# A change to a kernel

A Trainium2 kernel in raw Bass. Each change is traced through the code before it is run; then its result is given, and at the end why.

## The inputs

From the reference program:

~~~python
kernel_name = 'mk_sandwich_d1_jaxref_r8_345f2d'
~~~

The reference program's inputs, by name, type and shape:

~~~text
L0_attn_x: float32 [4, 256, 256]
L0_attn_norm_w: float32 [256]
L0_attn_in_proj_w: float32 [1024, 256]
L0_attn_conv_w: float32 [512, 1, 4]
L0_attn_conv_b: float32 [512]
L0_attn_x_proj_w: float32 [33, 512]
L0_attn_dt_w: float32 [512, 1]
L0_attn_dt_b: float32 [512]
L0_attn_A_log: float32 [512, 16]
L0_attn_D_param: float32 [512]
L0_attn_out_proj_w: float32 [256, 512]
L0_ffn_router_weight: float32 [32, 256]
L0_ffn_e_bias: float32 [32]
L0_ffn_Wg: float32 [32, 176, 256]
L0_ffn_Wu: float32 [32, 176, 256]
L0_ffn_Wd: float32 [32, 256, 176]
L0_ffn_sWg: float32 [352, 256]
L0_ffn_sWu: float32 [352, 256]
L0_ffn_sWd: float32 [256, 352]
~~~

## The kernel

This version passes the check below. Parts that the changes do not touch are left out, as marked.

~~~python
# ... lines 1 to 3 stand in the diff
from concourse import mybir
ALU = mybir.AluOpType
ACT = mybir.ActivationFunctionType
AX = mybir.AxisListType
F32 = mybir.dt.float32
F32R = mybir.dt.float32r
BF16 = mybir.dt.bfloat16
P = 128
BATCH, SEQ, D = 4, 256, 256
TOK = BATCH * SEQ
NT = TOK // P
HALF = 512
NH = TOK // HALF
TPH = NT // NH
KD = D // P
# ... lines 19 to 22 left out
NX = 2 * NS + 1
EPS = 1e-5
E, I, SI = 32, 176, 352
NG, TKG, TOPK = 8, 4, 8
GE = E // NG
SCALE = 2.5
NBS = (SI + P - 1) // P
NBE = E * I // P
assert NBE * P == E * I
NB = NBS + NBE
WB = 2 * KD * P + D
RING = 3
assert NBS == RING
# ... lines 36 to 45 stand in the diff
WARM0, WARM1, WARM2, WARM3 = 6, 8, 5, 6
MARK, NO_SCORE = -3.0e38, 3.0e38
OFF_NW = 0
OFF_CONV = OFF_NW + KD
OFF_CB = OFF_CONV + NQ * KC
OFF_XP = OFF_CB + NQ
OFF_DTW = OFF_XP + NQ * NX
OFF_DTB = OFF_DTW + NQ
OFF_AL = OFF_DTB + NQ
# ... lines 55 to 61 stand in the diff
        def sem(name):
            return ctx.enter_context(nc.semaphore(name))
        x_sb = sb("x_sb", [P, NT, D])
        x1 = sb("x1", [P, NT, D])
        wout = sb("wout", [P, NQ, D])
        par = sb("par", [P, NPAR])
        idn = sb("idn", [P, P])
        eb = sb("eb", [P, E])
        stats = sb("stats", [P, NT, 6])
        mv = sb("mv", [P, NT, 2])
        sd = sb("sd", [P, NT])
        rstd = sb("rstd", [P, NT])
        dv = sb("dv", [P, NT, 2])
        sdv = sb("sdv", [P, NT, 2])
        rdv = sb("rdv", [P, NT, 2])
        a_sb = sb("a_sb", [P, NQ * NS])
        xc = sb("xc", [P, NQ, TOK])
        sz = sb("sz", [P, NQ, TOK])
        ddiag = sb("ddiag", [P, NQ, P])
        selrow = sb("selrow", [NX, P])
        selc = sb("selc", [3 * 2 * NS, NS, P], BF16)
        with ExitStack() as early:
            def sbe(name, shape, dt=F32):
                return early.enter_context(nc.sbuf_tensor(name, shape, dt))
            xn = sbe("xn", [P, NT, D])
            cacc = sbe("cacc", [P, 2, TOK])
            win = sbe("win", [P, KD, 2 * DI])
            gap = 2 * NS // 4 * TOK - (NT * D + 2 * TOK + KD * 2 * DI)
            sbe("gap", [P, gap])
            xnh = sbe("xnh", [P, KD, TOK], F32R)
            xnl = sbe("xnl", [P, KD, TOK], F32R)
            winh = sbe("winh", [P, KD, 2 * DI], F32R)
            winl = sbe("winl", [P, KD, 2 * DI], F32R)
        with ExitStack() as scanning:
            def sbs(name, shape, dt=F32):
                return scanning.enter_context(nc.sbuf_tensor(name, shape, dt))
            bbc = sbs("bbc", [P, NS, TOK])
            xs = sbs("xs", [NX, TOK])
            xdt = sbs("xdt", [P, TOK])
            c3 = sbs("c3", [3 * 2 * NS, TOK], BF16)
            sp_abs = sbs("sp_abs", [P, TOK])
            sp_exp = sbs("sp_exp", [P, TOK])
            sp_w = sbs("sp_w", [P, TOK])
            sp_relu = sbs("sp_relu", [P, TOK])
            dt = sbs("dt", [P, 2, TOK])
            dtu = sbs("dtu", [P, 2, TOK])
            dbu = sbs("dbu", [P, 4, TOK])
            with ExitStack() as splitting:
                cmid = splitting.enter_context(nc.sbuf_tensor("cmid", [2 * NS, TOK], BF16))
                cres = splitting.enter_context(nc.sbuf_tensor("cres", [2 * NS, 2, TOK], F32))
            hs = sbs("hs", [P, 4, TOK])
# ... lines 113 to 129 stand in the diff
        hbuf = sb("hbuf", [P, 2, HALF])
        hh = sb("hh", [P, 2, HALF], F32R)
        hl = sb("hl", [P, 2, HALF], F32R)
        sfc = rt[:, 9, :]
# ... lines 134 to 139 stand in the diff
        s_id = sem("ident_loaded")
# ... lines 141 to 147 stand in the diff
        dve_step = sem("dve_step")
        s_var = sem("variance_ready")
        s_sd = sem("deviation_ready")
        s_x1 = sem("x1_ready")
        s_xn = sem("xn_ready")
        s_tp = sem("transposed")
        s_xnh = sem("xn_high_ready")
# ... lines 155 to 190 left out
        s_tp2 = sem("xf_transposed")
        s_lg = sem("logits_done")
        s_sc = sem("scores_ready")
        s_cmb = sem("combine_ready")
        s_cT = sem("combine_transposed")
        s_rwh = sem("router_weights_high_ready")
        s_rwl = sem("router_weights_low_ready")
# ... lines 198 to 207 stand in the diff
        s_h = sem("h_ready")
        s_hh = sem("h_high_ready")
        s_hl = sem("h_low_ready")
        s_wld = [sem(f"expert_weights_loaded{k}") for k in range(RING)]
        s_wh = sem("w_high_ready")
        s_wl = sem("w_low_ready")
        s_acc = sem("sums_copied")
# ... lines 215 to 220 left out
        def _(sp):
            xt = x.rearrange("b s d -> (b s) d").rearrange("(t p) d -> p t d", p=P)
            def load_x(g):
                sp.dma_start(x_sb[:, g * TPH:(g + 1) * TPH, :], xt[:, g * TPH:(g + 1) * TPH, :]).then_inc(s_x[g], 16)
            def load_w_in(g):
                sp.dma_start(win[:, :, g * DI:(g + 1) * DI], w_in[:, :, g * DI:(g + 1) * DI]).then_inc(s_win[g], 16)
            load_x(0)
            sp.dma_start(idn[:], ident_d).then_inc(s_id, 16)
            sp.dma_start(par[:], params).then_inc(s_par, 16)
# ... lines 230 to 232 left out
            sp.dma_start(selrow[:], sel_row_d).then_inc(s_sel, 16)
            sp.dma_start(selc[:], sel_c_d).then_inc(s_sel, 16)
            sp.dma_start(wout[:], w_out).then_inc(s_wout, 16)
            sp.dma_start(eb[:], e_bias.rearrange("(a e) -> a e", a=1).to_broadcast([P, E])).then_inc(s_wout, 16)
            sp.wait_ge(s_xs, 1)
            sp.dma_start(b_scratch, xs[0:NS, :]).then_inc(s_bw, 16)
            sp.wait_ge(s_bw, 16)
            sp.wait_ge(s_winl, 2)
            for k in range(4):
                if k:
                    sp.wait_ge(s_bbc, 16 * k)
                if k == 2:
                    sp.wait_ge(s_inp, 2 * NQ)
# ... lines 246 to 261 stand in the diff
                sp.dma_start(ot[:, g * TPH:(g + 1) * TPH, :], xn2[:, g * TPH:(g + 1) * TPH, :]).then_inc(s_out, 16)
            sp.wait_ge(s_out, 16 * NH)
        @block.tensor
        def _(pe):
            def keep_warm(n, bank, moving, cols):
                for _ in range(n):
                    nc.tensor.matmul(ps[:, bank, 0:cols], idn[:], moving, start=True, stop=True)
            pe.wait_ge(s_id, 16)
            keep_warm(WARM0, 7, idn[:], P)
            for g in range(NH):
                if g:
                    keep_warm(WARM1, 7, idn[:], P)
                for t in range(g * TPH, (g + 1) * TPH):
                    pe.wait_ge(s_xn, t + 1)
                    for k in range(KD):
                        mm = nc.tensor.transpose(ps[:, 2 * g + k, (t % TPH) * P:(t % TPH + 1) * P],
                                                 xn[:, t, k * P:(k + 1) * P], idn[:])
                mm.then_inc(s_tp, 1)
            keep_warm(WARM1, 7, idn[:], P)
            def in_proj(j):
                slot = IN_SLOT[j]
                rows = slice(j * P, (j + 1) * P)
                for h in range(NH):
                    if j == 0:
                        pe.wait_ge(s_xnl, KD * (h + 1))
                    cols = slice(h * HALF, (h + 1) * HALF)
                    for k in range(KD):
                        for n, (w, r) in enumerate(((winh, xnh), (winh, xnl), (winl, xnh))):
                            mm = nc.tensor.matmul(ps[:, 2 * slot + h, :], w[:, k, rows], r[:, k, cols],
                                                  start=(k == 0 and n == 0), stop=(k == KD - 1 and n == 2))
                mm.then_inc(s_inp, 1)
            def x_proj(j):
                pe.wait_ge(s_xc, j + 1)
                for h in range(NH):
                    mm = nc.tensor.matmul(ps[0:NX, 2 + h, :], par[:, OFF_XP + j * NX:OFF_XP + (j + 1) * NX],
                                          xc[:, j, h * HALF:(h + 1) * HALF], start=(j == 0), stop=(j == NQ - 1))
                mm.then_inc(s_xp, 1)
# ... lines 299 to 314 left out
            for h in range(NH):
                mm = nc.tensor.matmul(ps[:, 2 + h, :], selrow[:], xs[:, h * HALF:(h + 1) * HALF], start=True, stop=True)
            mm.then_inc(s_dtb, 1)
# ... lines 318 to 320 left out
            def c_bcast(n, wait):
                pe.wait_ge(*wait)
                for h in range(NH):
                    lhs = selc[:, n, :] if not in_loop(n) else selc[:, bass.ds(n, 1), :].rearrange("p a b -> p (a b)")
                    mm = nc.tensor.matmul(ps[:, 4 + h, :], lhs, c3[:, h * HALF:(h + 1) * HALF], start=True, stop=True)
                mm.then_inc(s_cb, 1)
            def y_skip(q, piece):
                cols = bass.ds(piece * QUARTER, QUARTER) if in_loop(piece) else slice(piece * QUARTER, (piece + 1) * QUARTER)
                nc.tensor.matmul(pair(3)[:, cols], ddiag[:, q, :], xc[:, q, cols], start=False, stop=False,
                                 skip_group_check=True)
            def y_add(slot, wait, first=False, last=False):
                pe.wait_ge(*wait)
                for h in range(NH):
                    mm = nc.tensor.matmul(ps[:, 6 + h, :], idn[:], hs[:, slot, h * HALF:(h + 1) * HALF],
                                          start=first, stop=last, skip_group_check=True)
                mm.then_inc(s_y, 1)
            pe.wait_ge(s_z, NQ)
            for q in range(NQ):
                for k in range(4):
                    u = NS * q + k
                    c_bcast(k, (s_hc, u) if u else (s_c3, 1))
                    if u == 0:
                        keep_warm(WARM2, 7, xc[:, 0, 0:HALF], HALF)
                    if k == 1 and q:
                        pe.wait_ge(s_yz, q)
                    if u:
                        y_add((k - 1) % 4, (s_hc, u), first=(k == 1), last=(k == 0))
# ... lines 348 to 351 left out
                with pe.Fori(1, 4) as j:
# ... lines 353 to 357 left out
            def out_proj(t, blocks):
                for q in blocks:
                    mm = nc.tensor.matmul(ps[:, t, 0:D], sz[:, q, t * P:(t + 1) * P], wout[:, q, :],
                                          start=(q == 0), stop=(q == NQ - 1))
                return mm
            def y_add_half(h):
                pe.wait_ge(s_hc, NS * NQ + h)
                nc.tensor.matmul(ps[:, 6 + h, :], idn[:], hs[:, 3, h * HALF:(h + 1) * HALF], start=False, stop=True,
# ... lines 366 to 372 left out
            for t in range(1, TPH):
                out_proj(t, range(NQ)).then_inc(s_o, 1)
            y_add_half(1)
            out_proj(TPH, range(NQ - 1))
            pe.wait_ge(s_yz, NQ + 1)
            out_proj(TPH, [NQ - 1]).then_inc(s_o, 1)
            for t in range(TPH + 1, NT):
                out_proj(t, range(NQ)).then_inc(s_o, 1)
            def transpose_xf(g):
                for t in range(g * TPH, (g + 1) * TPH):
                    pe.wait_ge(s_xf, t + 1)
                    for k in range(KD):
                        mm = nc.tensor.transpose(ps[:, 2 * k + g, (t % TPH) * P:(t % TPH + 1) * P],
                                                 xn2[:, t, k * P:(k + 1) * P], idn[:])
                mm.then_inc(s_tp2, 1)
            def logits(h):
                pe.wait_ge(s_xl, KD * (h + 1))
                pe.wait_ge(s_rwl, 1)
                cols = slice(h * HALF, (h + 1) * HALF)
                for k in range(KD):
                    for n, (w, r) in enumerate(((rwh, xfh), (rwh, xfl), (rwl, xfh))):
                        mm = nc.tensor.matmul(ps[0:E, LOGIT_BANK[h], :], w[:, k, :], r[:, k, cols],
                                              start=(k == 0 and n == 0), stop=(k == KD - 1 and n == 2))
                mm.then_inc(s_lg, 1)
# ... lines 397 to 419 stand in the diff
                    pe.wait_ge(s_sg, step - 1)
                for k in range(KD):
# ... lines 422 to 437 stand in the diff
                    mm = three(ps[:, 2 * dblk + half, :], slice(2 * KD * P + dblk * P, 2 * KD * P + (dblk + 1) * P),
                               hh[:, par2, :], hl[:, par2, :], slot, first, last)
                mm.then_inc(s_d, 1)
            def shared_down(i):
                down(i // NBS, i % 2, i % NBS, i + 1, i % NBS == 0, False)
            transpose_xf(0)
            keep_warm(WARM3, 1, idn[:], P)
            pe.wait_ge(s_xl, KD)
            for i in range(LEAD):
# ... lines 447 to 453 stand in the diff
                    transpose_xf(1)
                if i == NBS:
# ... lines 456 to 472 stand in the diff
                    bank, col = SUM_PLACE[t]
                    for k in range(KD):
                        mm = nc.tensor.transpose(ps[:, bank, col + k * P:col + (k + 1) * P],
# ... lines 476 to 491 stand in the diff
        @block.scalar
        def _(act):
            def deviations_x(g):
                ts = slice(g * TPH, (g + 1) * TPH)
                act.wait_ge(s_var, g + 1)
                nc.scalar.activation(sdv[:, ts, :], dv[:, ts, :], ACT.Sqrt).then_inc(s_sd, 1)
            def w_in_high(g):
                act.wait_ge(s_win[g], 16)
                nc.scalar.copy(winh[:, :, g * DI:(g + 1) * DI], win[:, :, g * DI:(g + 1) * DI]).then_inc(s_winh, 1)
            def xn_high(g):
                act.wait_ge(s_tp, g + 1)
                for k in range(KD):
                    nc.scalar.activation(xnh[:, k, g * HALF:(g + 1) * HALF], ps[:, 2 * g + k, :], ACT.Copy,
# ... lines 505 to 512 left out
            def first_tap(j):
                slot = IN_SLOT[j]
# ... lines 515 to 517 left out
                nc.scalar.activation(cacc[:, j % 2, :], pair(slot), ACT.Identity,
# ... lines 519 to 556 left out
            nc.scalar.copy(xs[:], ps[0:NX, 2:4, :].rearrange("p a b -> p (a b)")).then_inc(s_xs, 1)
# ... lines 558 to 561 left out
            nc.scalar.copy(xdt[:], pair(1)).then_inc(s_xdt, 1)
# ... lines 563 to 565 left out
            def decay(q, n, slot, wait):
                act.wait_ge(*wait)
                dst = pair(slot).rearrange("p (b s) -> p b s", b=BATCH)[:, :, 1:SEQ]
                src = dt[:, q % 2, :].rearrange("p (b s) -> p b s", b=BATCH)[:, :, 1:SEQ]
                sc = a_sb[:, bass.ds(n + NS * q, 1)] if in_loop(n) else a_sb[:, NS * q + n:NS * q + n + 1]
                nc.scalar.activation(dst, src, ACT.Exp, scale=sc).then_inc(s_da, 1)
# ... lines 572 to 574 left out
            for q in range(NQ):
# ... lines 576 to 581 left out
                with act.Fori(1, 4) as j:
                    for k in range(4):
                        decay(q, 4 * j + k, k % 2, (s_scan, 4 * j + (NS * q + k - 1)))
            def w_high(slot, wait_load, wait_down):
                act.wait_ge(s_wld[slot], wait_load)
                if wait_down is not None:
                    act.wait_ge(s_d, wait_down)
                nc.scalar.copy(wh[:, slot, :], wraw[:, slot, :]).then_inc(s_wh, 1)
            def deviation(g, s_v, s_dev):
                ts = slice(g * TPH, (g + 1) * TPH)
                act.wait_ge(s_v, g + 1)
                nc.scalar.activation(sd[:, ts], mv[:, ts, 1], ACT.Sqrt).then_inc(s_dev, 1)
            def x_high(g):
                act.wait_ge(s_tp2, g + 1)
                for k in range(KD):
                    nc.scalar.copy(xfh[:, k, g * HALF:(g + 1) * HALF], ps[:, 2 * k + g, :]).then_inc(s_xh, 1)
            def silu_gate(par2, step, first=False):
                act.wait_ge(s_g, step + 1)
                if not first:
                    act.wait_ge(s_h, step - 1)
                nc.scalar.activation(sg[:, par2, :], ps[:, GATE_BANK[par2], :], ACT.Silu).then_inc(s_sg, 1)
            def h_high(par2, step, first=False):
                act.wait_ge(s_h, step + 1)
                if not first:
                    act.wait_ge(s_d, step - 1)
                nc.scalar.copy(hh[:, par2, :], hbuf[:, par2, :]).then_inc(s_hh, 1)
            for b in range(NBS):
                w_high(b, 16, None)
            nc.scalar.copy(rwh[:], par[:, OFF_RW:OFF_RW + KD * E].rearrange("p (k e) -> p k e", k=KD)).then_inc(s_rwh, 1)
# ... lines 611 to 614 left out
            for i in range(LEAD):
# ... lines 616 to 618 left out
                if i == LEAD - 1:
                    w_high(0, 32, NBS + 1)
                if i == NBS - 1:
                    x_high(1)
                h_high(i % 2, i, i < 2)
                if i == NBS - 1:
                    for h in range(NH):
# ... lines 626 to 634 stand in the diff
                    h_high(0, 2 * RING * m + 2 * s)
                    if s + 1 < RING:
                        w_high(s + 1, 16 * m + 16, 2 * RING * m + (2 * (s + 1) - 3))
                    else:
                        w_high(0, 16 * m + 32, 2 * RING * m + (2 * RING - 3))
                    silu_gate(1, 2 * RING * m + (2 * s + 1))
                    h_high(1, 2 * RING * m + (2 * s + 1))
            w_high((NB - 1) % RING, 16 * ((NB - 1) // RING + 1), 2 * (NB - 1) - 3)
            for i in range(2 * TAIL):
                silu_gate(i % 2, 2 * (NB - TAIL) + i)
                h_high(i % 2, 2 * (NB - TAIL) + i)
                if i == TAIL:
                    act.wait_ge(s_d, 2 * NB - TAIL)
                    for k in range(KD):
                        nc.scalar.copy(xc[:, k, 0:HALF], ps[:, 2 * k, :]).then_inc(s_acc, 1)
            deviation(0, s_var4, s_sd4)
            act.wait_ge(s_d, 2 * NB)
            for k in range(KD):
                nc.scalar.copy(xc[:, k, HALF:TOK], ps[:, 2 * k + 1, :]).then_inc(s_acc, 1)
            deviation(1, s_var4, s_sd4)
        @block.gpsimd
        def _(pool):
            for g in range(2):
                rows = slice(g * DI, (g + 1) * DI)
                pool.wait_ge(s_winh, g + 1)
                nc.gpsimd.tensor_tensor(winl[:, :, rows], win[:, :, rows], winh[:, :, rows].bitcast(F32),
                                        ALU.subtract).then_inc(s_winl, 1)
            for t in range(NT):
                pool.wait_ge(s_xn, t + 1)
                nc.gpsimd.tensor_scalar(x1[:, t, :], x_sb[:, t, :], mv[:, t, 0:1], rdv[:, t, 0:1], ALU.subtract,
                                        ALU.mult).then_inc(s_x1, 1)
            def make_dtu(q):
# ... lines 667 to 669 left out
                nc.gpsimd.tensor_tensor(dtu[:, q % 2, :], dt[:, q % 2, :], xc[:, q, :], ALU.mult).then_inc(s_dtu, 1)
            def dbu_unit(q, n, slot, wait):
                if wait is not None:
                    pool.wait_ge(*wait)
                src = bbc[:, bass.ds(n, 1), :].rearrange("p a b -> p (a b)") if in_loop(n) else bbc[:, n, :]
                nc.gpsimd.tensor_tensor(dbu[:, slot, :], dtu[:, q % 2, :], src, ALU.mult).then_inc(s_dbu, 1)
            for q in range(NQ):
# ... lines 677 to 682 left out
                with pool.Fori(1, 4) as j:
# ... lines 684 to 689 left out
            def w_low_pool(slot, b):
                pool.wait_ge(s_wh, b + 1)
                nc.gpsimd.tensor_tensor(wl[:, slot, :], wraw[:, slot, :], wh[:, slot, :].bitcast(F32),
                                        ALU.subtract).then_inc(s_wl, 1)
            for b in range(NBS):
                w_low_pool(b, b)
            pool.wait_ge(s_rwh, 1)
            nc.gpsimd.tensor_tensor(rwl[:], par[:, OFF_RW:OFF_RW + KD * E].rearrange("p (k e) -> p k e", k=KD),
                                    rwh[:].bitcast(F32), ALU.subtract).then_inc(s_rwl, 1)
            def low(par2, step, first):
                pool.wait_ge(s_hh, step + 1)
                if not first:
                    pool.wait_ge(s_d, step - 1)
                nc.gpsimd.tensor_tensor(hl[:, par2, :], hbuf[:, par2, :], hh[:, par2, :].bitcast(F32),
                                        ALU.subtract).then_inc(s_hl, 1)
            for i in range(LEAD):
                if i == LEAD - 1:
                    w_low_pool(0, NBS)
                low(i % 2, i, i < 2)
            with pool.Fori(1, NB // RING) as m:
                for i in range(2 * RING):
                    low(i % 2, 2 * RING * m + i, False)
            for i in range(2 * (NB - TAIL), 2 * NB):
                low(i % 2, i, False)
        @block.vector
        def _(dve):
            count = [0]
            def after(ins):
                count[0] += 1
                ins.then_inc(dve_step, 1)
                dve.wait_ge(dve_step, count[0])
            def moments(src, g, s_ready):
                for t in range(g * TPH, (g + 1) * TPH):
                    last = nc.vector.bn_stats(stats[:, t, :], src(t))
                after(last)
                for t in range(g * TPH, (g + 1) * TPH):
                    last = nc.vector.bn_aggr(mv[:, t, :], stats[:, t, :])
                after(last)
                ts = slice(g * TPH, (g + 1) * TPH)
# ... lines 729 to 735 left out
            def both_norms(g):
# ... lines 737 to 745 left out
                nc.vector.scalar_tensor_tensor(out=dv[:, ts, 1], in0=dv[:, ts, 0], scalar=EPS, in1=mv[:, ts, 1],
                                               op0=ALU.mult, op1=ALU.add).then_inc(s_var, 1)
                dve.wait_ge(s_sd, g + 1)
                after(nc.vector.reciprocal(rdv[:, ts, :], sdv[:, ts, :]))
                for t in range(g * TPH, (g + 1) * TPH):
                    nc.vector.tensor_scalar(xn[:, t, :], x_sb[:, t, :], mv[:, t, 0:1], rdv[:, t, 1:2], ALU.subtract,
                                            ALU.mult).then_inc(s_xn, 1)
            def xn_low(g):
                dve.wait_ge(s_par, 16)
                for k in range(KD):
                    cols, nw = slice(g * HALF, (g + 1) * HALF), par[:, OFF_NW + k:OFF_NW + k + 1]
                    dve.wait_ge(s_xnh, KD * g + k + 1)
                    nc.vector.scalar_tensor_tensor(out=xnl[:, k, cols], in0=ps[:, 2 * g + k, :], scalar=nw,
                                                   in1=xnh[:, k, cols].bitcast(F32), op0=ALU.mult,
                                                   op1=ALU.subtract).then_inc(s_xnl, 1)
# ... lines 761 to 767 left out
            for j in range(NQ):
                slot = IN_SLOT[j]
# ... lines 770 to 781 left out
            nc.vector.tensor_scalar(a_sb[:], a_sb[:], -1.0, None, ALU.mult).then_inc(s_a, 1)
# ... lines 783 to 788 left out
            def correction(q):
                dve.wait_ge(act_sp, 5 * q + 3)
                nc.vector.scalar_tensor_tensor(out=sp_exp[:], in0=sp_w[:], scalar=1.0, in1=sp_exp[:],
                                               op0=ALU.subtract, op1=ALU.subtract).then_inc(s_cor, 1)
            def corrected(q):
                dve.wait_ge(act_sp, 5 * q + 4)
                dve.wait_ge(s_cor, 2 * q + 1)
                nc.vector.tensor_tensor(sp_relu[:], sp_relu[:], sp_exp[:], ALU.subtract).then_inc(s_cor, 1)
# ... lines 797 to 803 left out
            def scan(slot2, slot4, u, wait_y):
                dve.wait_ge(s_da, u + 1)
                first = not wait_y and u == 0
                dve.wait_ge(s_dbu0 if first else s_dbu, 1 if first else u)
                if wait_y:
                    dve.wait_ge(s_y, u - 3)
                nc.vector.tensor_tensor_scan(hs[:, slot4, :], pair(slot2), dbu[:, slot4, :], 0.0,
                                             ALU.mult, ALU.add).then_inc(s_scan, 1)
            def times_c(slot4, u1):
                dve.wait_ge(s_scan, u1)
                dve.wait_ge(s_cb, u1)
                nc.vector.tensor_tensor(hs[:, slot4, :], hs[:, slot4, :], pair(2), ALU.mult).then_inc(s_hc, 1)
            def gate_y(q):
                dve.wait_ge(s_y, NS * (q + 1))
                nc.vector.tensor_tensor(sz[:, q, :], pair(3), sz[:, q, :], ALU.mult).then_inc(s_yz, 1)
# ... lines 819 to 822 left out
            nc.vector.tensor_tensor(dtu[:, 0, :], dt[:, 0, :], xc[:, 0, :], ALU.mult).then_inc(s_dtu, 1)
            dve.wait_ge(s_z, 2)
            dve.wait_ge(s_xdt, 1)
            nc.vector.memset(ps[:, 0:4, :].rearrange("p a (b s) -> p (a b) s", s=SEQ)[:, :, 0:1], 0.0).then_inc(s_zero, 1)
            dve.wait_ge(s_bbc, 16)
            dve.wait_ge(s_dtu, 1)
            nc.vector.tensor_tensor(dbu[:, 0, :], dtu[:, 0, :], bbc[:, 0, :], ALU.mult).then_inc(s_dbu0, 1)
            dve.wait_ge(s_c3, 1)
            for q in range(NQ):
# ... lines 832 to 843 left out
                with dve.Fori(2, 4) as j:
# ... lines 845 to 847 left out
            for h in range(NH):
                cols = slice(h * HALF, (h + 1) * HALF)
                dve.wait_ge(s_scan, NS * NQ)
                dve.wait_ge(s_cb, NS * NQ)
                nc.vector.tensor_tensor(hs[:, 3, cols], hs[:, 3, cols], ps[:, 4 + h, :], ALU.mult).then_inc(s_hc, 1)
            def gate_last(h):
                cols = slice(h * HALF, (h + 1) * HALF)
                dve.wait_ge(s_y, NS * NQ + h)
                nc.vector.tensor_tensor(sz[:, NQ - 1, cols], ps[:, 6 + h, :], sz[:, NQ - 1, cols],
                                        ALU.mult).then_inc(s_yz, 1)
            gate_last(0)
            def resid(t):
                dve.wait_ge(s_o, t + 1)
                return nc.vector.tensor_tensor(x1[:, t, :], ps[:, t, 0:D], x1[:, t, :], ALU.add)
            def aggregate(g, s_ready):
                for t in range(g * TPH, (g + 1) * TPH):
                    last = nc.vector.bn_aggr(mv[:, t, :], stats[:, t, :])
                after(last)
                ts = slice(g * TPH, (g + 1) * TPH)
                nc.vector.tensor_scalar(mv[:, ts, 1], mv[:, ts, 1], EPS, None, ALU.add).then_inc(s_ready, 1)
            def norm_sum(g):
                inverse(g, s_sd2)
                for t in range(g * TPH, (g + 1) * TPH):
                    last = normed(x1[:, t, :], x1[:, t, :], t)
                return last
            def norm_x2(g):
                inverse(g, s_sd3)
                for t in range(g * TPH, (g + 1) * TPH):
                    normed(xn2[:, t, :], x2[:, t, :], t).then_inc(s_xf, 1)
            def make_x2(g):
                for t in range(g * TPH, (g + 1) * TPH):
                    last = nc.vector.tensor_tensor(x2[:, t, :], x_sb[:, t, :], x1[:, t, :], ALU.add)
                return last
            def x_low(g):
                for k in range(KD):
                    cols = slice(g * HALF, (g + 1) * HALF)
                    dve.wait_ge(s_xh, KD * g + k + 1)
                    nc.vector.tensor_tensor(xfl[:, k, cols], ps[:, 2 * k + g, :], xfh[:, k, cols].bitcast(F32),
                                            ALU.subtract).then_inc(s_xl, 1)
            def w_low(slot, wait_high):
                dve.wait_ge(s_wh, wait_high)
                nc.vector.tensor_tensor(wl[:, slot, :], wraw[:, slot, :], wh[:, slot, :].bitcast(F32),
                                        ALU.subtract).then_inc(s_wl, 1)
            def shared_step(par2, step):
                dve.wait_ge(s_sg, step + 1)
# ... lines 893 to 899 stand in the diff
                last = nc.vector.bn_stats(stats[:, t, :], x1[:, t, :])
            after(last)
            aggregate(0, s_var2)
            gate_last(1)
            after(norm_sum(0))
            after(make_x2(0))
            moments(lambda t: x2[:, t, :], 0, s_var3)
            norm_x2(0)
            for t in range(TPH, NT):
# ... lines 909 to 913 left out
            shared_step(0, 0)
            after(make_x2(1))
            moments(lambda t: x2[:, t, :], 1, s_var3)
            norm_x2(1)
            shared_step(1, 1)
            shared_step(0, 2)
            x_low(1)
            def r3(a):
# ... lines 922 to 928 stand in the diff
            after(nc.vector.tensor_tensor(r3(sfc), r3(scores), ebb, ALU.add))
            shared_step(1, 3)
            W = NT * NG
            def v(slot, part):
                return rt[:, slot, part * W:(part + 1) * W].rearrange("p (t g) -> p t g", t=NT)
            def pairs(part):
                return rt[:, 1, 2 * part * W:2 * (part + 1) * W].rearrange("p (t g e) -> p t g e", t=NT, g=NG)
            even, odd = r4(sfc)[:, :, :, 0:GE:2], r4(sfc)[:, :, :, 1:GE:2]
# ... lines 937 to 942 left out
            after(nc.vector.tensor_tensor(v(3, 0), v(2, 0), v(2, 3), ALU.add))
            for t in range(NT):
                last = nc.vector.max(rt[:, 5, t * NG:(t + 1) * NG], v(3, 0)[:, t, :])
            after(last)
            after(nc.vector.memset(rt[:, 5, 0:NT * NG].rearrange("p (t g) -> p t g", t=NT)[:, :, TKG:NG], NO_SCORE))
            for t in range(NT):
                last = nc.vector.match_replace(out=v(3, 1)[:, t, :], in_to_replace=rt[:, 5, t * NG:(t + 1) * NG],
# ... lines 950 to 999 stand in the diff
            for g in range(NH):
                dve.wait_ge(s_tp3, TPH * (g + 1))
                moments(sums, g, s_var4)
                inverse(g, s_sd4)
                for t in range(g * TPH, (g + 1) * TPH):
                    last = normed(x1[:, t, :], sums(t), t)
                after(last)
                for t in range(g * TPH, (g + 1) * TPH):
                    nc.vector.tensor_tensor(xn2[:, t, :], x2[:, t, :], x1[:, t, :], ALU.add).then_inc(s_fin, 1)
def in_loop(n):
    return not isinstance(n, int)
def kernel(**inputs):
    import concourse.bacc as bacc
    import ml_dtypes
    from concourse.bass_utils import run_bass_kernel_spmd as run
    def a(name):
        return np.asarray(inputs["L0_" + name])
    def rows(m, n):
        return m.reshape(n, P, -1).transpose(1, 0, 2)
    params = np.concatenate([
        rows(a("attn_norm_w"), KD).reshape(P, -1),
        rows(a("attn_conv_w").reshape(DI, KC), NQ).reshape(P, -1),
        rows(a("attn_conv_b"), NQ).reshape(P, -1),
        rows(a("attn_x_proj_w").T, NQ).reshape(P, -1),
        rows(a("attn_dt_w"), NQ).reshape(P, -1),
        rows(a("attn_dt_b"), NQ).reshape(P, -1),
        rows(a("attn_A_log"), NQ).reshape(P, -1),
        rows(a("attn_D_param"), NQ).reshape(P, -1),
        rows(a("ffn_router_weight").T, KD).reshape(P, -1),
    ], axis=1)
    pad = np.zeros((NB * P - E * I - SI, D), np.float32)
    def blocks(routed, shared):
        return np.concatenate([shared, pad, routed]).reshape(NB, P, D)
    def stationary(w):
        return w.reshape(NB, P, KD, P).transpose(0, 3, 2, 1).reshape(NB, P, KD * P)
    gate = stationary(blocks(a("ffn_Wg").reshape(E * I, D), a("ffn_sWg")))
    up = stationary(blocks(a("ffn_Wu").reshape(E * I, D), a("ffn_sWu")))
    down = blocks(a("ffn_Wd").transpose(0, 2, 1).reshape(E * I, D), a("ffn_sWd").T)
    sel_row = np.zeros((NX, P), np.float32)
    sel_row[NX - 1] = 1
# ... lines 1040 to 1049 stand in the diff
        "params": params,
        "w_out": rows(a("attn_out_proj_w").T, NQ),
        "e_bias": a("ffn_e_bias"),
        "w_moe": np.concatenate([gate, up, down], axis=2),
# ... lines 1054 to 1060 stand in the diff
    aps = [nc.dram_tensor(n, v.shape, mybir.dt.from_np(v.dtype), kind="ExternalInput").ap() for n, v in arrays.items()]
    aps.append(nc.dram_tensor("out", (BATCH, SEQ, D), F32, kind="ExternalOutput").ap())
    build(nc, *aps)
    return run(nc, [arrays], core_ids=[0]).results[0]["out"]
~~~

## The check

Each version is built for the chip and then run in the instruction-level simulator with its race detector on. The run must end, and the outputs must be finite and agree with the reference within bounds. A version can fail by a data race, a semaphore race, a deadlock, NaN or inf, wrong values, a read of memory that it has not written, or a refusal by the build. The simulator fills memory that was never written with NaN and refuses most reads of bytes that still belong to an earlier tile.

## Change 1, to the kernel above

~~~diff
--- before.py
+++ after.py
@@ -1,3 +1,4 @@
+import math
 from contextlib import ExitStack
 import concourse.bass as bass
 import numpy as np
@@ -36,10 +37,14 @@
 LEAD = NH * NBS
 TAIL = NB % RING
 assert TAIL == 2
-CW = 3 * E
-GATE_BANK, UP_BANK, CW_BANK = (4, 7), 5, 6
+GROUP = math.gcd(I, P)
+GPE, GPB = I // GROUP, P // GROUP
+FIRST_E = 4
+assert FIRST_E * GPE >= RING * GPB
+GATE_BANK, UP_BANK = (4, 7), (5, 6)
+ROUTER_BANK = UP_BANK[1]
 SUM_PLACE = [(0, 0), (0, D), (2, 0), (2, D), (4, 0), (5, 0), (6, 0), (7, 0)]
-LOGIT_BANK = (6, 1)
+LOGIT_BANK = (ROUTER_BANK, 1)
 IN_ORDER = (0, 1, 2, 4, 3, 5, 6, 7)
 IN_SLOT = (2, 3, 0, 2, 1, 0, 3, 2)
 QUARTER = TOK // 4
@@ -55,7 +60,7 @@
 OFF_DP = OFF_AL + NQ * NS
 OFF_RW = OFF_DP + NQ
 NPAR = OFF_RW + KD * E
-def build(nc, x, w_in, params, w_out, e_bias, w_moe, ident_d, sel_row_d, sel_c_d, sel_cw_d, out):
+def build(nc, x, w_in, params, w_out, e_bias, w_moe, ident_d, sel_row_d, sel_c_d, out):
     with ExitStack() as ctx:
         def sb(name, shape, dt=F32):
             return ctx.enter_context(nc.sbuf_tensor(name, shape, dt))
@@ -113,17 +118,15 @@
         wraw = sb("wraw", [P, RING, WB])
         wh = sb("wh", [P, RING, WB], F32R)
         wl = sb("wl", [P, RING, WB], F32R)
-        selcw = sb("selcw", [CW, NBE, P], BF16)
+        cwrow = sb("cwrow", [P, RING, TOK])
         xn2 = sb("xn2", [P, NT, D])
         x2 = sb("x2", [P, NT, D])
         xfh = sb("xfh", [P, KD, TOK], F32R)
         xfl = sb("xfl", [P, KD, TOK], F32R)
-        cw3 = sb("cw3", [CW, TOK], BF16)
+        cwT = sb("cwT", [P, NH, P])
         scoresT = sb("scoresT", [E, TOK])
         rwh = sb("rwh", [P, KD, E], F32R)
         rwl = sb("rwl", [P, KD, E], F32R)
-        cwb = sb("cwb", [P, 2, NT * E], BF16)
-        cwp = sb("cwp", [P, NT, 3, E])
         rt = sb("rt", [P, 10, NT * E])
         sg = sb("sg", [P, 2, HALF])
         m1 = sb("m1", [P, 2, HALF])
@@ -134,6 +137,7 @@
         ps = ctx.enter_context(nc.psum_tensor("ps", [P, 8, HALF], F32))
         def pair(k):
             return ps[:, 2 * k:2 * k + 2, :].rearrange("p a b -> p (a b)")
+        cw_scratch = nc.dram_tensor("cw_scratch", [E * GPE, TOK], F32, kind="Internal").ap()
         b_scratch = nc.dram_tensor("b_scratch", [NS, TOK], F32, kind="Internal").ap()
         s_x = [sem(f"x_loaded{g}") for g in range(NH)]
         s_par = sem("params_loaded")
@@ -141,7 +145,8 @@
         s_win = [sem(f"w_in_loaded{g}") for g in range(2)]
         s_wout = sem("w_out_loaded")
         s_sel = sem("selectors_loaded")
-        s_selcw = sem("cw_selector_loaded")
+        s_cws = [sem(f"cw_stored{k}") for k in range(2)]
+        s_cwl = [sem(f"cw_rows_loaded{k}") for k in range(RING)]
         s_bw = sem("b_rows_stored")
         s_bbc = sem("b_broadcast")
         s_out = sem("out_stored")
@@ -198,10 +203,9 @@
         s_scT = sem("scores_transposed")
         s_xh = sem("xf_high_ready")
         s_xl = sem("xf_low_ready")
-        s_cw3 = sem("combine_parts_ready")
+        s_cwT = sem("combine_copied")
         s_g = sem("gate_done")
         s_u = sem("up_done")
-        s_c = sem("cw_broadcast_done")
         s_d = sem("down_done")
         s_sg = sem("silu_gate_ready")
         s_m1 = sem("gated_ready")
@@ -246,16 +250,39 @@
                 src = b_scratch[4 * k:4 * k + 4, :].rearrange("(a n) t -> a n t", a=1).to_broadcast([P, 4, TOK])
                 sp.dma_start(bbc[:, 4 * k:4 * k + 4, :], src).then_inc(s_bbc, 16)
             sp.wait_ge(s_dbu, NS * NQ - 1)
-            sp.dma_start(selcw[:], sel_cw_d).then_inc(s_selcw, 16)
             for b in range(RING):
                 sp.dma_start(wraw[:, b, :], w_moe[b]).then_inc(s_wld[b], 16)
-            with sp.Fori(1, NB // RING) as m:
+            def load_weights(slot, b):
+                sp.wait_ge(s_wl, b + (1 - RING))
+                src = w_moe[bass.ds(b, 1), :, :].rearrange("p a w -> p (a w)") if in_loop(b) else w_moe[b]
+                sp.dma_start(wraw[:, slot, :], src).then_inc(s_wld[slot], 16)
+            def load_cw(slot, b):
+                groups = bass.ds(GPB * b + -GPB * NBS, GPB) if in_loop(b) else slice(GPB * (b - NBS), GPB * (b - NBS + 1))
+                src = cw_scratch[groups, :].rearrange("g (a t) -> g a t", a=1).to_broadcast([GPB, GROUP, TOK])
+                sp.dma_start(cwrow[:, slot, :], src).then_inc(s_cwl[slot], 16)
+            for b in range(NBS, NBS + RING):
+                load_weights(b % RING, b)
+                if b == NBS:
+                    sp.wait_ge(s_cwT, 1)
+                    cw_out = cw_scratch.rearrange("(e k) (t c) -> t e k c", k=GPE, t=TPH)
+                    for k, experts in enumerate((slice(0, FIRST_E), slice(FIRST_E, E))):
+                        n = experts.stop - experts.start
+                        for t in range(TPH):
+                            src = cwT[t * E + experts.start:t * E + experts.stop, :, :]
+                            src = src.rearrange("e (a h) p -> e a (h p)", a=1).to_broadcast([n, GPE, NH * P])
+                            sp.dma_start(cw_out[t, experts], src).then_inc(s_cws[k], 16)
+                    sp.wait_ge(s_cws[0], 16 * TPH)
+                load_cw(b % RING, b)
+            sp.wait_ge(s_cws[1], 16 * TPH)
+            with sp.Fori(2, NB // RING) as m:
                 for s in range(RING):
-                    sp.wait_ge(s_wl, RING * m + (s - RING + 1))
-                    sp.dma_start(wraw[:, s, :], w_moe[bass.ds(RING * m + s, 1), :, :].rearrange("a p w -> p (a w)")).then_inc(s_wld[s], 16)
+                    load_weights(s, RING * m + s)
+                    sp.wait_ge(s_h, 2 * RING * m + 2 * (s + 1 - RING))
+                    load_cw(s, RING * m + s)
             for b in range(NB - TAIL, NB):
-                sp.wait_ge(s_wl, b - RING + 1)
-                sp.dma_start(wraw[:, b % RING, :], w_moe[b]).then_inc(s_wld[b % RING], 16)
+                load_weights(b % RING, b)
+                sp.wait_ge(s_h, 2 * (b + 1 - RING))
+                load_cw(b % RING, b)
             ot = out.rearrange("b s d -> (b s) d").rearrange("(t p) d -> p t d", p=P)
             for g in range(NH):
                 sp.wait_ge(s_fin, TPH * (g + 1))
@@ -397,23 +424,20 @@
             def transpose_scores():
                 pe.wait_ge(s_sc, NH)
                 for t in range(NT):
-                    mm = nc.tensor.transpose(ps[:, CW_BANK, t * E:(t + 1) * E], scoresT[:, t * P:(t + 1) * P],
+                    mm = nc.tensor.transpose(ps[:, ROUTER_BANK, t * E:(t + 1) * E], scoresT[:, t * P:(t + 1) * P],
                                              idn[0:E, 0:E])
                 mm.then_inc(s_scT, 1)
-            def transpose_combine(h):
+            def transpose_combine():
                 pe.wait_ge(s_cmb, 1)
-                if h:
-                    pe.wait_ge(s_cw3, h)
-                for t in range(h * TPH, (h + 1) * TPH):
-                    mm = nc.tensor.transpose(ps[0:CW, CW_BANK, (t % TPH) * P:(t % TPH + 1) * P],
-                                             cwp[:, t, :, :].rearrange("p a e -> p (a e)"), idn[:])
+                for h in range(NH):
+                    mm = nc.tensor.transpose(ps[:, ROUTER_BANK, h * P:(h + 1) * P], rt[:, 0, h * P:(h + 1) * P], idn[:])
                 mm.then_inc(s_cT, 1)
             def three(dst, w_cols, rhs_h, rhs_l, slot, start, stop):
                 for n, (w, r) in enumerate(((wh, rhs_h), (wh, rhs_l), (wl, rhs_h))):
                     mm = nc.tensor.matmul(dst, w[:, slot, w_cols], r, start=(start and n == 0), stop=(stop and n == 2),
                                           skip_group_check=True)
                 return mm
-            def gate_up(half, par2, slot, b, step, first):
+            def gate_up(half, par2, slot, b, step, up_bank, up_wait, first=False):
                 cols = slice(half * HALF, (half + 1) * HALF)
                 pe.wait_ge(s_wl, b + 1)
                 if not first:
@@ -422,16 +446,14 @@
                     mm = three(ps[:, GATE_BANK[par2], :], slice(k * P, (k + 1) * P), xfh[:, k, cols], xfl[:, k, cols],
                                slot, k == 0, k == KD - 1)
                 mm.then_inc(s_g, 1)
-                if not (first and step == 0):
-                    pe.wait_ge(s_h, step)
+                if up_wait is not None:
+                    pe.wait_ge(*up_wait)
                 for k in range(KD):
-                    mm = three(ps[:, UP_BANK, :], slice((KD + k) * P, (KD + k + 1) * P), xfh[:, k, cols],
+                    mm = three(ps[:, up_bank, :], slice((KD + k) * P, (KD + k + 1) * P), xfh[:, k, cols],
                                xfl[:, k, cols], slot, k == 0, k == KD - 1)
                 mm.then_inc(s_u, 1)
-            def weigh(half, b):
-                lhs = selcw[:, bass.ds(b - NBS, 1), :].rearrange("p a b -> p (a b)") if in_loop(b) else selcw[:, b - NBS, :]
-                nc.tensor.matmul(ps[:, CW_BANK, :], lhs, cw3[:, half * HALF:(half + 1) * HALF],
-                                 start=True, stop=True).then_inc(s_c, 1)
+            def routed_gate_up(half, slot, b, step):
+                gate_up(half, half, slot, b, step, UP_BANK[half], (s_h, step - 1))
             def down(half, par2, slot, steps, first, last):
                 pe.wait_ge(s_hl, steps)
                 for dblk in range(KD):
@@ -447,7 +469,7 @@
                 if i == NBS:
                     logits(1)
                     shared_down(i - 1)
-                gate_up(i // NBS, i % 2, i % NBS, i % NBS, i, i < 2)
+                gate_up(i // NBS, i % 2, i % NBS, i % NBS, i, UP_BANK[0], (s_h, i) if i else None, i < 2)
                 if i == 0:
                     logits(0)
                 if i == NBS - 1:
@@ -456,17 +478,14 @@
                     transpose_scores()
                 if i and i != NBS:
                     shared_down(i - 1)
-            gate_up(0, 0, 0, NBS, LEAD, False)
-            for h in range(NH):
-                transpose_combine(h)
-            pe.wait_ge(s_cw3, NH)
-            pe.wait_ge(s_selcw, 16)
+            gate_up(0, 0, 0, NBS, LEAD, UP_BANK[0], (s_h, LEAD))
+            transpose_combine()
+            pe.wait_ge(s_cwT, 1)
             with pe.Fori(1, NB // RING) as m:
                 for i in range(2 * RING):
                     prev, nxt = (i - 1) % (2 * RING), i + 1
-                    weigh(i % 2, RING * m + i // 2)
                     down(prev % 2, prev % 2, prev // 2, 2 * RING * m + i, False, False)
-                    gate_up(nxt % 2, nxt % 2, nxt // 2 % RING, RING * m + nxt // 2, 2 * RING * m + nxt, False)
+                    routed_gate_up(nxt % 2, nxt // 2 % RING, RING * m + nxt // 2, 2 * RING * m + nxt)
             def transpose_sums(h):
                 pe.wait_ge(s_acc, KD * (h + 1))
                 for t in range(h * TPH, (h + 1) * TPH):
@@ -476,16 +495,12 @@
                                                  xc[:, k, t * P:(t + 1) * P], idn[:])
                     mm.then_inc(s_tp3, 1)
             first_step = 2 * (NB - TAIL)
-            for i in range(2 * TAIL):
+            down(1, 1, (NB - TAIL - 1) % RING, first_step, False, False)
+            for i in range(1, 2 * TAIL):
                 b = NB - TAIL + i % TAIL
-                if i:
-                    gate_up(i // TAIL, i % 2, b % RING, b, first_step + i, False)
-                weigh(i // TAIL, b)
-                if i == 0:
-                    down(1, 1, (b - 1) % RING, first_step, False, False)
-                else:
-                    down((i - 1) // TAIL, (i - 1) % 2, (NB - TAIL + (i - 1) % TAIL) % RING, first_step + i, False,
-                         (i - 1) % TAIL == TAIL - 1)
+                gate_up(i // TAIL, i % 2, b % RING, b, first_step + i, UP_BANK[i % 2], (s_h, first_step + i - 1))
+                down((i - 1) // TAIL, (i - 1) % 2, (NB - TAIL + (i - 1) % TAIL) % RING, first_step + i, False,
+                     (i - 1) % TAIL == TAIL - 1)
             transpose_sums(0)
             down(1, 1, (NB - 1) % RING, 2 * NB, False, True)
             transpose_sums(1)
@@ -626,9 +641,8 @@
                         act.wait_ge(s_lg, h + 1)
                         nc.scalar.activation(scoresT[:, h * HALF:(h + 1) * HALF], ps[0:E, LOGIT_BANK[h], :],
                                              ACT.Sigmoid).then_inc(s_sc, 1)
-            for h in range(NH):
-                act.wait_ge(s_cT, h + 1)
-                nc.scalar.copy(cw3[:, h * HALF:(h + 1) * HALF], ps[0:CW, CW_BANK, :]).then_inc(s_cw3, 1)
+            act.wait_ge(s_cT, 1)
+            nc.scalar.copy(cwT[:], ps[:, ROUTER_BANK, 0:NH * P].rearrange("p (h t) -> p h t", h=NH)).then_inc(s_cwT, 1)
             with act.Fori(1, NB // RING) as m:
                 for s in range(RING):
                     silu_gate(0, 2 * RING * m + 2 * s)
@@ -893,7 +907,7 @@
                 dve.wait_ge(s_u, step + 1)
                 if step >= 2:
                     dve.wait_ge(s_hl, step - 1)
-                nc.vector.tensor_tensor(hbuf[:, par2, :], ps[:, UP_BANK, :], sg[:, par2, :], ALU.mult).then_inc(s_h, 1)
+                nc.vector.tensor_tensor(hbuf[:, par2, :], ps[:, UP_BANK[0], :], sg[:, par2, :], ALU.mult).then_inc(s_h, 1)
             dve.wait_ge(s_x1, NT)
             for t in range(TPH):
                 after(resid(t))
@@ -922,7 +936,7 @@
                 return a.rearrange("p (t e) -> p t e", t=NT)
             def r4(a):
                 return a.rearrange("p (t g e) -> p t g e", t=NT, g=NG)
-            scores = ps[:, CW_BANK, 0:NT * E]
+            scores = ps[:, ROUTER_BANK, 0:NT * E]
             dve.wait_ge(s_wout, 32)
             dve.wait_ge(s_scT, 1)
             ebb = eb[:].rearrange("p (a e) -> p a e", a=1).to_broadcast([P, NT, E])
@@ -950,50 +964,48 @@
                                                in_values=v(3, 0)[:, t, :], imm_value=MARK)
             after(last)
             after(nc.vector.tensor_scalar(v(2, 0), v(3, 1), MARK, None, ALU.is_equal))
+            shared_step(0, 4)
             gm = rt[:, 2, 0:W].rearrange("p (t g e) -> p t g e", t=NT, e=1).to_broadcast([P, NT, NG, GE])
             after(nc.vector.tensor_tensor(r4(rt[:, 4, :]), r4(sfc), gm, ALU.mult))
             after(nc.vector.tensor_scalar(rt[:, 4, :], rt[:, 4, :], 0.0, None, ALU.add))
             for t in range(NT):
                 last = nc.vector.max(rt[:, 5, t * TOPK:(t + 1) * TOPK], rt[:, 4, t * E:(t + 1) * E])
-            shared_step(0, 4)
             after(last)
             for t in range(NT):
                 last = nc.vector.match_replace(out=rt[:, 6, t * E:(t + 1) * E],
                                                in_to_replace=rt[:, 5, t * TOPK:(t + 1) * TOPK],
                                                in_values=rt[:, 4, t * E:(t + 1) * E], imm_value=MARK)
             after(last)
+            shared_step(1, 5)
             after(nc.vector.scalar_tensor_tensor(out=rt[:, 7, :], in0=rt[:, 6, :], scalar=MARK, in1=scores,
                                                  op0=ALU.is_equal, op1=ALU.mult))
             after(nc.vector.tensor_reduce(rt[:, 5, 0:NT], r3(rt[:, 7, :]), AX.X, ALU.add))
             after(nc.vector.tensor_scalar(rt[:, 5, 0:NT], rt[:, 5, 0:NT], 1e-20, None, ALU.add))
             after(nc.vector.reciprocal(rt[:, 5, NT:2 * NT], rt[:, 5, 0:NT]))
             inv = rt[:, 5, NT:2 * NT].rearrange("p (t e) -> p t e", e=1).to_broadcast([P, NT, E])
-            after(nc.vector.scalar_tensor_tensor(out=r3(rt[:, 0, :]), in0=r3(rt[:, 7, :]), scalar=SCALE, in1=inv,
-                                                 op0=ALU.mult, op1=ALU.mult))
-            after(nc.vector.tensor_copy(cwb[:, 0, :], rt[:, 0, :]))
-            after(nc.vector.tensor_tensor(rt[:, 1, :], rt[:, 0, :], cwb[:, 0, :], ALU.subtract))
-            nc.vector.tensor_copy(cwp[:, :, 0, :], r3(cwb[:, 0, :]))
-            after(nc.vector.tensor_copy(cwb[:, 1, :], rt[:, 1, :]))
-            nc.vector.tensor_copy(cwp[:, :, 1, :], r3(cwb[:, 1, :]))
-            nc.vector.tensor_tensor(cwp[:, :, 2, :], r3(rt[:, 1, :]), r3(cwb[:, 1, :]), ALU.subtract).then_inc(s_cmb, 1)
-            shared_step(1, 5)
-            def routed_step(par2, step):
+            nc.vector.scalar_tensor_tensor(out=r3(rt[:, 0, :]), in0=r3(rt[:, 7, :]), scalar=SCALE, in1=inv,
+                                           op0=ALU.mult, op1=ALU.mult).then_inc(s_cmb, 1)
+            def routed_step(half, par2, slot, step, loads):
                 dve.wait_ge(s_sg, step + 1)
                 dve.wait_ge(s_u, step + 1)
                 dve.wait_ge(s_h, step - 1)
-                nc.vector.tensor_tensor(m1[:, par2, :], ps[:, UP_BANK, :], sg[:, par2, :], ALU.mult).then_inc(s_m1, 1)
+                up_bank = UP_BANK[par2]
+                nc.vector.tensor_tensor(m1[:, par2, :], ps[:, up_bank, :], sg[:, par2, :], ALU.mult).then_inc(s_m1, 1)
                 dve.wait_ge(s_m1, step + (1 - LEAD))
-                dve.wait_ge(s_c, step + (1 - LEAD))
+                dve.wait_ge(s_cwl[slot], loads)
                 dve.wait_ge(s_hl, step - 1)
-                nc.vector.tensor_tensor(hbuf[:, par2, :], ps[:, CW_BANK, :], m1[:, par2, :], ALU.mult).then_inc(s_h, 1)
+                weights = cwrow[:, slot, :].rearrange("p (t h c) -> p h t c", t=TPH, h=NH)[:, half, :, :]
+                nc.vector.tensor_tensor(hbuf[:, par2, :].rearrange("p (t c) -> p t c", t=TPH), weights,
+                                        m1[:, par2, :].rearrange("p (t c) -> p t c", t=TPH), ALU.mult).then_inc(s_h, 1)
             with dve.Fori(1, NB // RING) as m:
                 for s in range(RING):
-                    routed_step(0, 2 * RING * m + 2 * s)
+                    routed_step(0, 0, s, 2 * RING * m + 2 * s, 16 * m)
                     w_low((s + 1) % RING, RING * m + (s + 2))
-                    routed_step(1, 2 * RING * m + (2 * s + 1))
+                    routed_step(1, 1, s, 2 * RING * m + (2 * s + 1), 16 * m)
             w_low((NB - 1) % RING, NB)
-            for i in range(2 * (NB - TAIL), 2 * NB):
-                routed_step(i % 2, i)
+            for i in range(2 * TAIL):
+                b = NB - TAIL + i % TAIL
+                routed_step(i // TAIL, i % 2, b % RING, 2 * (NB - TAIL) + i, 16 * (b // RING))
             def sums(t):
                 bank, col = SUM_PLACE[t]
                 return ps[:, bank, col:col + D]
@@ -1040,10 +1052,6 @@
     sel_c = np.zeros((3, 2 * NS, NS, P), ml_dtypes.bfloat16)
     for n in range(NS):
         sel_c[:, NS + n, n] = 1
-    sel_cw = np.zeros((CW, NBE * P), ml_dtypes.bfloat16)
-    for e in range(E):
-        for part in range(3):
-            sel_cw[part * E + e, e * I:(e + 1) * I] = 1
     arrays = {
         "x": a("attn_x"),
         "w_in": rows(a("attn_in_proj_w").T, KD),
@@ -1054,7 +1062,6 @@
         "ident": np.eye(P, dtype=np.float32),
         "sel_row": sel_row,
         "sel_c": sel_c.reshape(3 * 2 * NS, NS, P),
-        "sel_cw": sel_cw.reshape(CW, NBE, P),
     }
     arrays = {n: np.ascontiguousarray(v) for n, v in arrays.items()}
     nc = bacc.Bacc("TRN2", target_bir_lowering=False, num_devices=1)
~~~

### Trace

1. Inventory of the hunks.
- Constants: GROUP, GPE, GPB, FIRST_E; UP_BANK becomes (5, 6) and ROUTER_BANK 6.
- SBUF: `cwrow` and `cwT` replace `selcw` and `cw3`; `cwb` and `cwp` go; DRAM `cw_scratch` is new.
- Semaphores: `s_cws`, `s_cwl`, `s_cwT` in; `s_selcw`, `s_c`, `s_cw3` out.
- SP: `load_weights`, the stores of `cwT`, and `load_cw`.
- PE: `weigh` removed, one `transpose_combine`, two up banks, a new tail.
- ACT: one copy to `cwT`.
- DVE: `shared_step(0, 4)` and `(1, 5)` move, `s_cmb` moves, `routed_step` reads `cwrow`.
- Host: `sel_cw` removed from both the arrays and the signature.

2. Constants. NBE = 32*176/128 = 44, NBS = 3, NB = 47, LEAD = 6, NB//RING = 15, TAIL = 2. gcd(176, 128) = 16, so GPE = 11 and GPB = 8. `cw_scratch` is [352, 1024]. The assert gives 4*11 = 44 >= 24.

3. Does the new layout expose an alias? The buffers from `wraw` on reuse the scan region, with `bbc` at 0..65536 (NS = 16). `selcw` took 11264 bytes and `cwrow` takes 12288; `cw3` took 2048 and `cwT` takes 1024; `cwb` and `cwp` release 1024 + 3072. `cwrow` is 27648..39936, inside `bbc`. SP waits `s_dbu >= NS * NQ - 1` first, which covers the pool's reads of `bbc`. `cwT` is 72704..73728, over `xdt`, long consumed. `rt` is 78336..88576 and `sg` 88576..92672, over the softplus scratch; `m1`, `hbuf`, `hh`, `hl` end at 109056, over `dt`, `dtu` and the start of `dbu`. All are written after the scans, which the `s_xf`, `s_xl`, `s_g` and `s_h` chain follows. The total shrinks.

4. Combine transpose. `rt[:, 0, h*P:(h+1)*P]` holds column t*32+e, so the transpose puts (t%4, e) on partitions and the token on columns h*128 + p of bank 6. Is bank 6 still being read as `scores`? The last read is the op writing `rt[:, 7, :]`, closed by `after`, before the op with `then_inc(s_cmb, 1)`; PE waits on that. ACT waits `s_cT >= 1` and copies all 128 partitions to `cwT`. PE then waits `s_cwT >= 1` before any up matmul enters bank 6 at step 7.

5. Stores. `cw_out[t, experts]` has shape [n, 11, 256], and the source, with a step-0 dim for k, is the same. Partitions come from dim 0 alone, as the Trainium skill (SBUF) demands. The DRAM column is t*256 + h*128 + p. Four stores carry `s_cws[0]` and the wait is 64, the full count; `s_cws[1]` likewise. The early row loads for b = 3, 4, 5 read groups 0..23, inside rows 0..43. Later groups wait on `s_cws[1]`.

6. Row loads. Block b reads groups 8(b-3) to 8(b-3)+7; the last, b = 46, ends at 352. Each group repeats 16 times, 128 rows. Row r of the routed weights belongs to expert r//176 = (r//16)//11, which matches. DVE views the row as `"p (t h c) -> p h t c"` and takes `half`, giving [128, 4, 128] in the token order of `m1`.

7. Slot reuse of `cwrow`. b = 6 waits `s_h >= 8`: block 3 is steps 6 and 7. b = 25 waits 46: block 22 is steps 44 and 45. b = 45 waits 86 and b = 46 waits 88, each one past block b-3. DVE waits 16*m in the loop; m = 1 needs 16, m = 14 needs 224. The tail needs 240: slot 0 gets b = 3..45, fifteen loads, and slot 1 gets b = 4..46, fifteen. The next load on a semaphore follows consumption, so the shared-semaphore hazard of two DMAs in flight does not arise.

8. Up banks. Step 6 uses bank 5 after `s_h >= 6`. Step 7 uses bank 6 with `s_h >= 6`. Step 8 uses bank 5 with `s_h >= 7`, so step 6 was read. Middle: step 49 waits 48, hence step 47 is done. Tail: steps 91, 92, 93 wait 90, 91, 92, covering 89, 90, 91. The in-loop step 90 is half 0, b = 45, slot 0, as the DVE tail's i = 0 expects. PE and DVE therefore never share a bank here.

9. Can SP block progress? The weights for b = 4 sit behind `s_cwT`. That needs `s_cmb`, which needs shared steps up to 5, and PE's step 6, which needs `s_wl >= 4` and block 3 only. Block 3 is loaded before the wait. In steady state `load_weights(b + 1)` sits behind h = 2(b-2), whose steps and the interleaved `w_low` need blocks up to b-2, already issued. No cycle. SP's blocks are 3..5, then 6..44, then 45 and 46, each once.

10. DVE moves. Step 4 needs only gate/up 4; step 5 needs PE's wait `s_h >= 5`, met by step 4. Moving them ahead of unrelated `rt` work loses no `after`: the preceding op is already awaited, and the op after `match_replace` still has its `after(last)` first. The `max` chain keeps its own `after(last)`.

11. Tail sums. `transpose_sums(1)` writes banks 4 to 7 after `s_acc >= 4`, and ACT reaches that after `s_d >= 94`, when every gate and up bank has been read. `transpose_sums(0)` touches only banks 0 and 2, whose half finished.

12. DMA shapes. For a loop index the weight source is `rearrange("p a w -> p (a w)")` on [1, 128, 768], giving [1, 98304] against a destination of [128, 768]. The element order is the same, row-major, and so is the count, so the bytes land right if only the counts must agree. The row load has the same trait: [8, 16, 1024] into [128, 1024], also equal in order. The Trainium skill says a DMA's engine count is the largest k up to 16 that divides the slowest non-size-1 dim of both patterns, which does not require equal shapes; whether the builder refuses unequal shapes it does not say. The question stays the main uncertainty.

13. Weighing. Counts, banks, aliases and DRAM order all close. The riskiest new access is the `cwrow` overwrite, closed by `sp.wait_ge(s_h, 2 * RING * m + 2 * (s + 1 - RING))` together with `s_cwl[slot]`. A refusal over DMA shapes remains possible, but no printed line establishes it. The forecast is a pass.

Verdict before the run: it passes the check (chance of passing: 72 in 100).

### Result

The version passed the check.

## Why change 1 passed

A near version failed with a semaphore race:

~~~text
SemaphoreRace: SP (I-90) waits for semaphore $108 cw_stored >= 64, which can be met by SP (I-81) (incremented it to 16), SP (I-82) (incremented it to 32), SP (I-83) (incremented it to 48), SP (I-84) (incremented it to 64) and also by SP (I-85) (incremented it to 80), SP (I-86) (incremented it to 96), SP (I-87) (incremented it to 112), SP (I-88) (incremented it to 128): on hardware the wait may pass after either.
~~~

From that version to this one:

~~~diff
--- before.py
+++ after.py
@@ -146,5 +146,5 @@
         s_wout = sem("w_out_loaded")
         s_sel = sem("selectors_loaded")
-        s_cws = sem("cw_stored")
+        s_cws = [sem(f"cw_stored{k}") for k in range(2)]
         s_cwl = [sem(f"cw_rows_loaded{k}") for k in range(RING)]
         s_bw = sem("b_rows_stored")
@@ -266,13 +266,13 @@
                     sp.wait_ge(s_cwT, 1)
                     cw_out = cw_scratch.rearrange("(e k) (t c) -> t e k c", k=GPE, t=TPH)
-                    for experts in (slice(0, FIRST_E), slice(FIRST_E, E)):
+                    for k, experts in enumerate((slice(0, FIRST_E), slice(FIRST_E, E))):
                         n = experts.stop - experts.start
                         for t in range(TPH):
                             src = cwT[t * E + experts.start:t * E + experts.stop, :, :]
                             src = src.rearrange("e (a h) p -> e a (h p)", a=1).to_broadcast([n, GPE, NH * P])
-                            sp.dma_start(cw_out[t, experts], src).then_inc(s_cws, 16)
-                    sp.wait_ge(s_cws, 16 * TPH)
+                            sp.dma_start(cw_out[t, experts], src).then_inc(s_cws[k], 16)
+                    sp.wait_ge(s_cws[0], 16 * TPH)
                 load_cw(b % RING, b)
-            sp.wait_ge(s_cws, 16 * 2 * TPH)
+            sp.wait_ge(s_cws[1], 16 * TPH)
             with sp.Fori(2, NB // RING) as m:
                 for s in range(RING):
~~~

The easiest place to break is the early wait in the stores of `cwT`. Eight DMAs leave SP back to back, four for experts 0 to 3 and four for the rest, and SP wants to go on once only the first four have landed.

The near version put all eight on one `s_cws` and waited for 64. Its message says that SP (I-90)'s wait can be met by I-81 to I-84 and also by I-85 to I-88. The count 64 can be filled partly by the second group, so rows that `load_cw` reads might not have landed.

Here `s_cws = [sem(f"cw_stored{k}") for k in range(2)]` and `.then_inc(s_cws[k], 16)` give each group its own count. `sp.wait_ge(s_cws[0], 16 * TPH)` is then the full total of its four stores. The loads for blocks 3, 4 and 5 read groups 0 to 23, inside the 44 that this group writes. `sp.wait_ge(s_cws[1], 16 * TPH)` covers the rest before block 6.

The rule is in the message, and the Trainium skill (DMA) agrees: DMAs in flight on one semaphore can fill each other's count.

On a chip. No chip run of this version is shown, and a pass in the simulator leaves that open.

The trace in hindsight. The forecast was right. Step 5 decided it: "Four stores carry `s_cws[0]` and the wait is 64, the full count". It never says why one semaphore for both groups would fail, and step 13 names the `cwrow` overwrite as riskiest instead.

Step 3 is false in one place: "`sg` 88576..92672, over the softplus scratch". On its own layout that scratch ends at 92160, so the last 512 bytes of `sg` lie over `dt`. The order it gives still covers them. Step 10's "Step 4 needs only gate/up 4" is too narrow: `shared_step` also waits `s_hl >= 3` there, for the pool's low part of step 2, which does not depend on the moved `rt` work. Its offsets take NS = 16, which stands on a left-out line.

The result settles step 12's doubt: the build takes [1, 98304] into [128, 768] and [8, 16, 1024] into [128, 1024].

To carry over. When several DMAs are issued back to back and a wait needs only the first group, check that the awaited value is the semaphore's full total up to and including that group, and that every other increment of that semaphore is either counted in that value or ordered after the wait or after the increments that the wait counts. Then check that the reads before the second group's wait stay inside the bytes that the first group writes.
